# A change to a kernel

A Trainium2 kernel in raw Bass. Each change is traced through the code before it is run; then its result is given, and at the end why.

## The inputs

The reference program's inputs, by name, type and shape:

~~~text
x: float32 [4, 512, 128]
ctx_1024: float32 [4, 154, 128]
mask_SxS2_bk1: bool [512, 154]
mask_BxS2_bf0: bool [4, 154]
L0_attn_W_q: float32 [128, 128]
L0_attn_b_q: float32 [128]
L0_attn_W_k: float32 [128, 128]
L0_attn_b_k: float32 [128]
L0_attn_W_v: float32 [128, 128]
L0_attn_b_v: float32 [128]
L0_attn_W_o: float32 [128, 128]
L0_attn_b_o: float32 [128]
L0_xattn_Wq: float32 [128, 128]
L0_xattn_bq: float32 [128]
L0_xattn_Wk: float32 [128, 128]
L0_xattn_bk: float32 [128]
L0_xattn_Wv: float32 [128, 128]
L0_xattn_bv: float32 [128]
L0_xattn_Wo: float32 [128, 128]
L0_xattn_bo: float32 [128]
L0_ffn_Wg: float32 [8, 128]
L0_ffn_W1: float32 [8, 128, 512]
L0_ffn_b1: float32 [8, 512]
L0_ffn_W2: float32 [8, 512, 128]
L0_ffn_b2: float32 [8, 128]
L1_attn_Wq: float32 [128, 128]
L1_attn_bq: float32 [128]
L1_attn_Wk: float32 [128, 128]
L1_attn_bk: float32 [128]
L1_attn_Wv: float32 [128, 128]
L1_attn_bv: float32 [128]
L1_attn_Wo: float32 [128, 128]
L1_attn_bo: float32 [128]
L1_attn_rel_k: float32 [257, 8]
L1_attn_rel_v: float32 [257, 8]
L1_xattn_Wq: float32 [128, 128]
L1_xattn_bq: float32 [128]
L1_xattn_Wk: float32 [128, 128]
L1_xattn_bk: float32 [128]
L1_xattn_Wv: float32 [128, 128]
L1_xattn_bv: float32 [128]
L1_xattn_Wo: float32 [128, 128]
L1_xattn_bo: float32 [128]
L1_ffn_g1: float32 [128]
L1_ffn_g2: float32 [128]
L1_ffn_wq: float32 [128, 1024]
L1_ffn_wk: float32 [128, 256]
L1_ffn_wv: float32 [128, 256]
L1_ffn_wo: float32 [1024, 128]
L1_ffn_router_w: float32 [128, 8]
L1_ffn_router_b: float32 [8]
L1_ffn_w1: float32 [8, 128, 256]
L1_ffn_w2: float32 [8, 128, 256]
L1_ffn_w3: float32 [8, 256, 128]
~~~

## The kernel

This version passes the check below. Parts that the changes do not touch are left out, as marked.

~~~python
from contextlib import ExitStack
import concourse.bass as bass
from concourse import mybir
ALU = mybir.AluOpType
ACT = mybir.ActivationFunctionType
AX = mybir.AxisListType
F32 = mybir.dt.float32
BF16 = mybir.dt.bfloat16
P = 128
B = 4
S = 512
NT = S // P
H = 16
DK = P // H
KS = 154
KP = 160
NPER = KP // 32
HG = 4
NG4 = H // HG
GR = P // NG4
KW = 256
MASKED = -1e30
# ... lines 23 to 25 left out
E1, HID1 = 8, 512
E2, HID2 = 8, 256
CAP = B * S // 8
NTT = B * NT
REGION = 2560
NS = NTT + E1 - 1
XROWS = E1 * REGION + 24 * P
NZ = -(-XROWS // P // 4 // 4)
NXB = 6
HQ, HKV, KD = 16, 4, 64
NG = HQ // HKV
NU = S // DK
# ... lines 38 to 46 left out
ROWB = ["A_bk", "A_bv", "A_bo", "B_bv", "B_bo", "D_bv", "D_bo", "E_bv", "E_bo", "F_g1", "F_g2", "G_rb", "rank", "index"]
# ... lines 48 to 50 left out
class Chain:
    def __init__(self, eng, sem, per_turn):
        self.eng, self.sem, self.per_turn = eng, sem, per_turn
# ... lines 54 to 64 left out
    def wait(self, n):
        self.eng.wait_ge(self.sem, self.base + n)
    def end(self):
        assert self.n == self.per_turn, (self.n, self.per_turn)
def decoder(nc, t, out, last="G"):
# ... lines 70 to 72 left out
    with ctx:
        def sb(name, shape, dt=F32):
            return ctx.enter_context(nc.sbuf_tensor(name, shape, dt))
        def sem(name):
            return ctx.enter_context(nc.semaphore(name))
        ps = ctx.enter_context(nc.psum_tensor("ps", [P, 8, 512], F32))
# ... lines 79 to 84 left out
        row = {n: rowb[:, i, :] for i, n in enumerate(ROWB)}
        identb = sb("identb", [P, P], BF16)
        cpick = sb("cpick", [P, 2, P], BF16)
        cmask = sb("cmask", [P, 2, P], BF16)
        dec_row = sb("dec_row", [P, S])
        dec_col = sb("dec_col", [P, NT])
        vmask = sb("vmask", [P, NPER, GR])
# ... lines 92 to 95 left out
        rvcol = sb("rvcol", [P, 1])
        xmask = sb("xmask", [P, 2, KW], BF16)
        amask = sb("amask", [P, NT, KW], BF16)
        kmask = sb("kmask", [P, B, KW], BF16)
        sel = sb("sel", [P, NPER, P], BF16)
        xmaskT = sb("xmaskT", [P, NPER, KP], BF16)
        kcol = sb("kcol", [P, B, NPER])
        pcol = sb("pcol", [P, NPER])
        mt = sb("mt", [P, NT, P], BF16)
        mT = sb("mT", [P, S], BF16)
        rk = sb("rk", [P, RKW])
        rkc = sb("rkc", [P, 2])
# ... lines 108 to 115 stand in the diff
        fwq, fwk = (a.rearrange("p (m n) -> p m n", m=2) for a in (fwq, fwk))
        fwo, gw3 = (a.rearrange("p (m n) -> p m n", n=P) for a in (fwo, gw3))
        gw1, gw2 = (a.rearrange("p (e n) -> p e n", e=E2) for a in (gw1, gw2))
# ... lines 119 to 121 left out
        gwr = sb("gwr", [P, E2])
# ... lines 123 to 140 left out
        slot4 = sb("slot4", [P, NTT], mybir.dt.int32)
        rows4 = sb("rows4", [P, NS], mybir.dt.int32)
        expert4 = sb("expert4", [P, NS], mybir.dt.int32)
# ... lines 144 to 150 left out
        def cut(n):
            used[0] += n
            assert used[0] <= ARENA, used[0]
            return arena[:, used[0] - n:used[0]]
        b2all = arena[:, ARENA - E1 * P:ARENA].rearrange("p (e n) -> p e n", e=E1)
        s_const = [sem("s_const%d" % i) for i in range(5)]
        s_prep = sem("s_prep")
        s_zero = sem("s_zero")
        s_own = sem("s_own")
# ... lines 160 to 167 stand in the diff
        DH = dict(A=(0, 0), B=(0, 1), C=(0, 2), E=(1, 0), F=(1, 1), G=(1, 2))
        s_aq, s_akv, s_aqr, s_akvr, s_akvp, s_abd, s_aout, s_aao, s_aT, s_aTc = map(sem, (
# ... lines 170 to 172 left out
        XA["B"] = XA["E"] = {n: sem(f"s_x_{n}") for n in (
                "kv", "kt", "vrep", "kbd", "vs", "qp", "qt", "mask", "sc", "top", "mt", "mT", "mTc", "st", "exp", "pv", "o")}
# ... lines 175 to 189 left out
        amask_in, kmask_in = (cut(NT * KS).bitcast(mybir.dt.int32).rearrange("p (t k) -> p t k", k=KS) for _ in range(2))
        causal_in = cut(4 * P).rearrange("p (a n) -> p a n", n=P)
        assert used[0] <= X_END
        used[0] = X_END + NT * P
        xmask_in = cut(2 * KP).rearrange("p (t k) -> p t k", k=KP)
# ... lines 195 to 210 left out
                ins = nc.tensor.transpose(ps[:, 0, i * P:(i + 1) * P], src[:, i, :], c["ident"])
# ... lines 212 to 217 left out
        def dve_norm(dve, ch, b, k, keep=None, src=x, dst=xn):
# ... lines 219 to 260 left out
        def dve_residual(dve, ch, b, ph, g, src=x, dst=x):
# ... lines 262 to 265 left out
        def pe_A(pe, b):
            pe_X_context(pe, b, "B")
            pe_transpose(pe, b, "A")
            if b:
                pe.wait_ge(SC["seen"], b)
# ... lines 271 to 284 left out
            if b:
                pe.wait_ge(SC["slot"], b)
# ... lines 287 to 298 left out
        def act_A(act, b):
# ... lines 300 to 305 left out
            nc.scalar.copy(aoT[:, :], ps[:, 1, :]).then_inc(s_aTc, 1)
        def dve_A(dve, ch, b):
# ... lines 308 to 315 stand in the diff
            for z in range(2):
                dve.wait_ge(s_akv, b * NT + 2 * z + 2)
                o = ps[:, 2 + z, :].rearrange("p (a n) -> p a n", a=2)
                wide = lambda n: row[n].unsqueeze(1).to_broadcast([P, 2, P])
# ... lines 320 to 337 left out
            ch(nc.vector.reciprocal(TA["den"], TA["den"]))
            for i in range(NT):
                nc.vector.tensor_tensor(TA["ao"][:, i * P:(i + 1) * P].rearrange("p (h e) -> p h e", h=H),
                                        o[:, i, 0:P].rearrange("p (h e) -> p h e", h=H),
                                        den[:, i, :].unsqueeze(2).to_broadcast([P, H, DK]), ALU.mult).then_inc(s_aao, 1)
            nc.vector.tensor_tensor(bmask, amask[:, :, 0:KP], kmask[:, b:b + 1, 0:KP].to_broadcast([P, NT, KP]), ALU.min)\
                .then_inc(XA["B"]["mask"], 1)
            dve.wait_ge(XA["B"]["mask"], b + 1)
            ch(nc.vector.tensor_reduce(TX["open"], bmask[:, :, 0:KS], AX.X, ALU.max))
            ch(nc.vector.tensor_scalar(TX["gate"], TX["open"], MASKED / 2, None, ALU.is_gt))
            ch(nc.vector.reciprocal(TX["open"], TX["gate"]))
            ch(nc.vector.tensor_tensor(TX["gate"], TX["gate"], TX["open"], ALU.mult))
# ... lines 350 to 353 left out
        def pe_X_context(pe, b, k):
# ... lines 355 to 357 left out
            nc.tensor.matmul(ps[:, XBANK[k], 0:KP], w[k + "_k"], flat[:, 0:KP], start=True, stop=True).then_inc(s["kv"], 1)
# ... lines 359 to 362 left out
        def pe_X(pe, b, k):
# ... lines 364 to 366 left out
            mask = bmask if k == "B" else xmask
            pe.wait_ge(s["kbd"], both(k, b) + 1)
            pe.wait_ge(s["qt"], both(k, b) + 1)
            if k == "B":
                pe.wait_ge(s["mask"], both(k, b) + 1)
            def scores(n):
# ... lines 373 to 376 left out
                for g in range(NG4):
                    rows = slice(GR * g, GR * (g + 1))
# ... lines 379 to 387 left out
            def keys(j):
                for g in range(NG4):
# ... lines 390 to 392 left out
                    rows = slice(GR * g, GR * (g + 1))
                    nc.tensor.matmul(ps[:, n % 6, :], kbd[rows, j * P:(j + 1) * P], q_t[rows, :], start=True, stop=False,
                                     skip_group_check=True, tile_position=(GR * g, 0))
            def shift(j):
                for g in range(NG4):
                    rows = slice(GR * g, GR * (g + 1))
# ... lines 399 to 455 left out
        def act_X(act, b, k):
# ... lines 457 to 468 left out
            nc.scalar.copy(mT[:, :], ps[:, 4, :]).then_inc(s["mTc"], 1)
            if k == "B":
                act.wait_ge(s_flipped, NPER + 5)
            for n in range(NPER * NG4):
# ... lines 473 to 476 left out
                nc.scalar.activation(TX[f"pt{j % 2}{g}"], ps[:, n % 6, :], ACT.Exp, scale=scale,
                                     bias=kcol[:, b, j:j + 1] if k == "B" else pcol[:, j:j + 1]).then_inc(s["exp"], 1)
        def dve_X_values(dve, b, k):
            s = XA[k]
            dve.wait_ge(s["kv"], both(k, b) * 2 + 2)
            nc.vector.tensor_tensor(TX["vrep"].rearrange("p (a n) -> p a n", a=NPER),
                                    ps[:, XBANK[k] + 1:XBANK[k] + 3, :].rearrange("p a n -> p (a n)")[:, 0:NPER * P]
                                    .rearrange("p (a n) -> p a n", a=NPER),
                                    row[k + "_bv"].unsqueeze(1).to_broadcast([P, NPER, P]), ALU.add).then_inc(s["vrep"], 1)
        def dve_X(dve, ch, b, k):
            s = XA[k]
# ... lines 488 to 493 stand in the diff
            for n in range(NXH):
                i, hp, bank = n // 2, n % 2, 4 * (n % 2)
                dve.wait_ge(s["sc"], both(k, b) * NXH + n + 1)
                nc.vector.tensor_reduce(top_x[:, i, :, 2 * hp:2 * hp + 2],
                                        ps[:, bank:bank + NG4, 0:2 * KP].rearrange("p g (h k) -> p g h k", h=2)[:, :, :, 0:KS],
                                        AX.X, ALU.max).then_inc(s["top"], 1)
# ... lines 500 to 524 left out
        def pool_X(pool, b, k):
            s = XA[k]
            pool.wait_ge(s["kt"], both(k, b) + 1)
            nc.gpsimd.tensor_tensor(kbd.rearrange("p (h k) -> p h k", h=HG), TX["kt"].unsqueeze(1).to_broadcast([P, HG, KP]),
                                    m4.unsqueeze(2).to_broadcast([P, HG, KP]), ALU.mult).then_inc(s["kbd"], 1)
            pool.wait_ge(s["vrep"], both(k, b) + 1)
            nc.gpsimd.tensor_tensor(vs.rearrange("p j (g n) -> p j g n", g=NG4),
                                    TX["vrep"].rearrange("p (j g n) -> p j g n", j=NPER, g=NG4),
                                    vmask[:, :, :].unsqueeze(2).to_broadcast([P, NPER, NG4, GR]), ALU.mult).then_inc(s["vs"], 1)
# ... lines 534 to 537 left out
        def dve_first(ch, logits, best, oh, done=None, then=None):
# ... lines 539 to 546 left out
        SC = {n: sem("s_c_" + n) for n in ("gate", "seen", "oh", "rank", "slot", "zero", "sent", "count", "table", "w1", "tx", "xt", "h", "hs",
                                           "y", "yb")}
        SC_ld = [sem("s_c_ld%d" % i) for i in range(NXB)]
        SC_st = [sem("s_c_st%d" % i) for i in range(4)]
        SC_yg = [sem("s_c_yg%d" % i) for i in range(B)]
# ... lines 552 to 559 left out
        xs_d = nc.dram_tensor("xs_d", (XROWS, P), F32, kind="Internal").ap()
        mine = lambda a, b: a[:, b * NT:(b + 1) * NT]
        def pe_C_gate(pe, b):
# ... lines 563 to 565 left out
                                       start=True, stop=True)
            ins.then_inc(SC["gate"], 1)
        def pe_masks(pe):
            pe.wait_ge(SH[0]["xn"], turn("B", 0)[1] * NT + 1)
            pe.wait_ge(s_zero, 2)
            pe.wait_ge(s_prep, 4)
            for j in range(NPER):
                at = j * P % KP
                for i in range(NT):
                    ins = nc.tensor.matmul(ps[:, 2 + j, i * P:(i + 1) * P], amask[:, i, at:at + P], identb[:, :],
                                           start=True, stop=True)
                ins.then_inc(s_flip, 1)
            for j in range(NPER):
                at = j * P % KP
                nc.tensor.matmul(ps[:, j // 4, j % 4 * P:j % 4 * P + P], selw[:, j, :], identb[:, :], start=True, stop=True)
                o = ps[:, 7, j * KP:(j + 1) * KP] if j < 3 else ps[:, 1, P + (j - 3) * KP:P + (j - 2) * KP]
# ... lines 582 to 587 left out
        def act_masks(act):
            for j in (0, 2, 4):
                act.wait_ge(s_flip, j + 1)
                nc.scalar.copy(amaskT[:, j, :], ps[:, 2 + j, :]).then_inc(s_flipped, 1)
            act.wait_ge(s_flip, NPER + 1)
            nc.scalar.copy(sel[:, 0:4, :].rearrange("p a n -> p (a n)"), ps[:, 0, :]).then_inc(s_flipped, 1)
        def dve_masks(dve):
# ... lines 595 to 598 left out
            nc.vector.tensor_copy(sel[:, 4, :], ps[:, 1, 0:P]).then_inc(s_flipped, 1)
            flat = xmaskT[:, :, :].rearrange("p j n -> p (j n)")
# ... lines 601 to 619 stand in the diff
            act_transpose(act, b, "C")
        def dve_C_gate(dve, ch, b):
            dve_norm(dve, ch, b, "C", src=own_x(b), dst=own_xn(b))
        def dve_C_choose(dve, ch, b):
            dve.wait_ge(SC["gate"], b + 1)
            nc.vector.tensor_copy(clog, ps[:, 1, 0:NT * E1].rearrange("p (i e) -> p i e", i=NT)).then_inc(SC["seen"], 1)
            dve.wait_ge(SC["seen"], b + 1)
            dve_first(ch, clog, gs["m1"], mine(oh4, b), lambda ins: ins.then_inc(SC["oh"], 1))
        def pe_C_rank(pe, b):
            pe.wait_ge(SC["oh"], b + 1)
            if b:
                pe.wait_ge(SC["slot"], b)
            rank = ps[:, 7, 0:NT * E1]
            nc.tensor.matmul(rank, c["tri"], mine(oh4, b).rearrange("p i e -> p (i e)"), start=True, stop=False, skip_group_check=True)
# ... lines 634 to 640 left out
            ins.then_inc(SC["rank"], 1)
        def dve_C_slot(dve, ch, b):
            dve.wait_ge(SC["oh"], b + 1)
            ch(nc.vector.tensor_reduce(csum[:, :], mine(oh4, b).rearrange("p i e -> p e i"), AX.X, ALU.add))
            dve.wait_ge(SC["rank"], b + 1)
# ... lines 646 to 653 left out
            nc.vector.tensor_copy(mine(slot4, b), gs["top"][:, :]).then_inc(SC["slot"], 1)
        def pool_C_send(pool, b):
            pool.wait_ge(SC["slot"], b + 1)
            if b == 0:
                pool.wait_ge(SC["zero"], 16 * 4)
            for n in range(b * NT, (b + 1) * NT):
                nc.gpsimd.indirect_dma_start(xs_d, bass.IndirectOffsetOnAxis(ap=slot4[:, n:n + 1], axis=0), XN4[:, n, :], None)\
                    .then_inc(SC["sent"], 16)
# ... lines 662 to 670 left out
                nc.tensor.transpose(ps[:, s % 2, 0:P], XB[s % NXB], c["ident"]).then_inc(SC["tx"], 1)
# ... lines 672 to 712 left out
        def dve_tiles(ch, done):
            V = nc.vector
            index = row["index"]
# ... lines 716 to 734 left out
        def dve_C(dve, ch):
# ... lines 736 to 739 left out
            dve_tiles(ch, SC["table"])
            dve.wait_ge(SC["table"], 1)
            def copy(s):
                dve.wait_ge(SC["tx"], s + 1)
                if s >= 2:
                    dve.wait_ge(SC["h"], s - 1)
                V.tensor_copy(TC[f"xT{s % 2}"], ps[:, s % 2, 0:P]).then_inc(SC["xt"], 1)
            copy(0)
            copy(1)
            for s in range(NS):
# ... lines 750 to 755 left out
                V.tensor_tensor(TC[f"y{s % 4}"], ps[:, 4 + s % 2, 0:P], b2all[:, bass.ds(e, 1), :].rearrange("p o n -> p (o n)"),
                                ALU.add).then_inc(SC["yb"], 1)
        def dve_C_add(dve, ch, b):
            dve.wait_ge(SC_yg[b], 16 * NT)
# ... lines 760 to 762 left out
        def sp_C(sp):
            sp.wait_ge(SC["sent"], 16 * NTT)
            sp.wait_ge(SC["table"], 1)
            def load(s):
                r = sp.value_load(rows4[0:1, s:s + 1], min_val=0, max_val=XROWS - P)
                if s >= NXB:
                    sp.wait_ge(SC["tx"], s - NXB + 1)
                sp.dma_start(XB[s % NXB], xs_d[bass.ds(r, P), :]).then_inc(SC_ld[s % NXB], 16)
            for s in range(NXB):
                load(s)
            for s in range(NS):
                r = sp.value_load(rows4[0:1, s:s + 1], min_val=0, max_val=XROWS - P)
                sp.wait_ge(SC["yb"], s + 1)
                sp.dma_start(xs_d[bass.ds(r, P), :], TC[f"y{s % 4}"]).then_inc(SC_st[s % 4], 16)
                if s + NXB < NS:
                    load(s + NXB)
        def pool_C(pool):
            pool.wait_ge(SC["table"], 1)
            for s in range(NS):
# ... lines 782 to 784 left out
                nc.gpsimd.tensor_copy(TC[f"w{s % 2}"], cw1[:, bass.ds(e, 1), :].rearrange("p o n -> p (o n)")).then_inc(SC["w1"], 1)
            for z in range(4):
                pool.wait_ge(SC_st[z], 16 * len(range(z, NS, 4)))
            for n in range(NTT):
                nc.gpsimd.indirect_dma_start(YG[:, n, :], None, xs_d, bass.IndirectOffsetOnAxis(ap=slot4[:, n:n + 1], axis=0))\
                    .then_inc(SC_yg[n // NT], 16)
        SDq = [sem("s_d_ldq%d" % i) for i in range(2)]
        SD = {n: sem("s_d_" + n) for n in ("qsp", "ldk", "ldv", "kp", "kt", "qt", "v", "spill", "ld", "a", "rk", "rv", "sc", "max", "exp", "t", "pta",
                                           "ptv", "pv", "oex", "sum", "rin", "ee", "r", "yn", "y2", "yst", "ao", "at")}
        used[0] = 0
        NW = NU // 4
        QD = NU // 2
# ... lines 797 to 804 stand in the diff
        KT, VT = (tmp[:, :], q_t[:, :]), (xnT[:, :], xn[:, :, :].rearrange("p i n -> p (i n)"))
        QO = x[:, :, :].rearrange("p i n -> p (i n)")
# ... lines 807 to 814 left out
        q_s, k_s, v_s, x_s, y1_s, y2_s = (nc.dram_tensor(n, (B, P, S), F32, kind="Internal").ap()
                                          for n in ("q_s", "k_s", "v_s", "x_s", "y1_s", "y2_s"))
# ... lines 817 to 906 left out
        def sp_D_other(sp, b, g, halves=(0, 1)):
# ... lines 908 to 933 left out
        def pe_D(pe):
            def scores(Q):
# ... lines 936 to 951 left out
                for par in range(2):
                    for z in range(2):
# ... lines 954 to 956 left out
                        r0 = k0 - 8 * u + (RK0 if z == 0 else P)
# ... lines 958 to 966 left out
                    ins = nc.tensor.transpose(ps[:, TB[j % 2], i * P:(i + 1) * P], PB[k % 6][:, i * P:(i + 1) * P], c["ident"])
# ... lines 968 to 1045 left out
        def act_D(act):
# ... lines 1047 to 1053 left out
            def copy(k):
                Q, j = k // 4, k % 4
                act.wait_ge(SD["t"], k + 1)
                if Q >= 2:
                    act.wait_ge(SD["pv"], 4 * (Q - 1))
                if Q == 0:
                    act.wait_ge(SD["spill"], 48 * B)
                nc.scalar.copy(PT[:, Q % 2, j, :], ps[:, TB[0], :]).then_inc(SD["pta"], 1)
# ... lines 1062 to 1080 left out
        def dve_D(dve):
# ... lines 1082 to 1086 left out
            def copy(k):
                Q, j = k // 4, k % 4
                dve.wait_ge(SD["t"], k + 1)
                if Q >= 2:
                    dve.wait_ge(SD["pv"], 4 * (Q - 1))
                nc.vector.tensor_copy(PT[:, Q % 2, j, :], ps[:, TB[1], :]).then_inc(SD["ptv"], 1)
            def pick(Q):
# ... lines 1094 to 1209 left out
        own4, other4, x4 = (rv[:, i * B * S:(i + 1) * B * S] for i in range(3))
# ... lines 1211 to 1352 left out
        def act_F(act, b):
# ... lines 1354 to 1367 left out
            def copy(n, h):
                wd = (unit(n)[1] + 1) * P
                act.wait_ge(SF["t"], b * 2 * NUF + 2 * n + h + 1)
                if n == 0 and h == 0:
                    act.wait_ge(SF["qr"], b * NTQ + NTQ)
                if n >= 2:
                    act.wait_ge(SF["pv"], b * 2 * NUF + 2 * (n - 1))
                nc.scalar.copy(PTF[n % 2][h][:, 0:wd], ps[:, FTB[h], 0:wd]).then_inc(SF["ptc"], 1)
# ... lines 1376 to 1444 left out
        def pool_F(pool, b):
            for a in range(NTQ):
# ... lines 1447 to 1463 stand in the diff
            pe_transpose(pe, b, "G", yn4(b))
            for i in range(NT):
                ins = nc.tensor.matmul(ps[:, 7, i * E2:(i + 1) * E2], xnT[:, i * P:(i + 1) * P], gwr[:, :],
                                       start=True, stop=True)
            ins.then_inc(SG["gate"], 1)
# ... lines 1469 to 1471 left out
        def act_G_second(act, b):
            act.wait_ge(SG["d"], b + 1)
            nc.scalar.activation(gs["e2"][:, :], gs["t1"][:, :], ACT.Exp).then_inc(SG["e2"], 1)
        def dve_G_gate(dve, ch, b):
# ... lines 1476 to 1478 left out
            dve.wait_ge(SG["gate"], b + 1)
# ... lines 1480 to 1485 left out
            dve_first(ch, junk, gs["m2"], ohk[:, :, 1, :], lambda ins: ins.then_inc(SG["oh"], 1),
                      lambda: V.tensor_tensor(gs["t1"][:, :], gs["m2"][:, :], gs["m1"][:, :], ALU.subtract).then_inc(SG["d"], 1))
        def pe_G_count(pe, b):
            pe.wait_ge(SG["oh"], b + 1)
            if b:
                pe.wait_ge(SG["pick"], b)
            cum = ps[:, 7, 64:64 + NT * CE]
            nc.tensor.matmul(cum, c["tri"], TG["oh"], start=True, stop=False, skip_group_check=True)
# ... lines 1494 to 1500 left out
            ins.then_inc(SG["cum"], 1)
        def dve_G_seen(dve, b):
            dve.wait_ge(SG["cum"], b + 1)
            nc.vector.tensor_copy(TG["cum"], ps[:, 7, 64:64 + NT * CE]).then_inc(SG["seen"], 1)
        def dve_G_pick(dve, ch, b):
            V = nc.vector
            lg, oh1, oh2, pos, junk = (gt[n][:, :, :] for n in ("logit", "oh1", "oh2", "pos", "junk"))
            S_ = {n: a[:, :] for n, a in gs.items()}
            ohk = TG["oh"].rearrange("p (i k e) -> p i k e", i=NT, k=2)
            cum = TG["cum"].rearrange("p (i k e) -> p i k e", i=NT, k=2)
            dve.wait_ge(SG["e2"], b + 1)
# ... lines 1512 to 1514 left out
            dve.wait_ge(SG["seen"], b + 1)
# ... lines 1516 to 1520 left out
            idx = row["index"][:, 0:E2].unsqueeze(1).to_broadcast([P, NT, E2])
            V.tensor_reduce(S_["t1"], oh1, AX.X, ALU.add)
            V.tensor_reduce(S_["t2"], oh2, AX.X, ALU.add)
            V.tensor_tensor(pos, oh1, idx, ALU.mult)
            ch(V.tensor_tensor(lg, oh2, idx, ALU.mult))
            V.tensor_reduce(S_["a1"], pos, AX.X, ALU.add)
            V.tensor_reduce(S_["a2"], lg, AX.X, ALU.add)
            V.tensor_tensor(S_["cy"], S_["s1"], S_["t1"], ALU.mult)
            ch(V.tensor_tensor(S_["cz"], S_["s2"], S_["t2"], ALU.mult))
# ... lines 1530 to 1536 stand in the diff
                ins = V.scalar_tensor_tensor(xo4(b)[:, i, :], yn4(b)[:, i, :], gs["cz"][:, i:i + 1], xo4(b)[:, i, :], ALU.mult, ALU.add)
            ch(ins)
        GB = 5
        def pe_G_rank(pe, b):
            pe.wait_ge(SG["pick"], b + 1)
            if b:
                pe.wait_ge(SG["slot"], b)
            rank = ps[:, GB, 0:NT * E2]
            nc.tensor.matmul(rank, c["tri"], mine(oh4, b).rearrange("p i e -> p (i e)"), start=True, stop=False, skip_group_check=True)
# ... lines 1546 to 1552 left out
            ins.then_inc(SG["rank"], 1)
        def dve_G_slot(dve, ch, b):
            pos = gt["pos"][:, :, :]
            ch(nc.vector.tensor_reduce(csum[:, :], mine(oh4, b).rearrange("p i e -> p e i"), AX.X, ALU.add))
            dve.wait_ge(SG["rank"], b + 1)
# ... lines 1558 to 1561 left out
            ch(nc.vector.tensor_tensor(pos, ps[:, GB, 0:NT * E2].rearrange("p (i e) -> p i e", i=NT),
                                       base8[:, :].unsqueeze(1).to_broadcast([P, NT, E2]), ALU.add))
            ch(nc.vector.tensor_tensor(pos, pos, mine(oh4, b), ALU.mult))
            ch(nc.vector.tensor_reduce(gs["top"][:, :], pos, AX.X, ALU.add))
# ... lines 1566 to 1574 stand in the diff
            pe.wait_ge(SG["table"], 1)
            def flip(s):
# ... lines 1577 to 1583 stand in the diff
                pe.wait_ge(SC["xt"], NS + s + 1)
                if s >= 2:
                    pe.wait_ge(SG["p"], s - 1)
                for j in range(2 * NC2):
                    ins = nc.tensor.matmul(ps[:, 2 + j // NC2 + 2 * (s % 2), j % NC2 * P:j % NC2 * P + P],
                                           TG[f"w{s % 2}"][:, j * P:(j + 1) * P], TG[f"xT{s % 2}"], start=True, stop=True)
                ins.then_inc(SC["h"], 1)
                return e
            def result(s, e):
                pe.wait_ge(SC["hs"], NS * NC1 + s + 1)
                if s >= 2:
                    pe.wait_ge(SC["yb"], NS + s - 1)
# ... lines 1596 to 1609 left out
        def act_G(act):
            nc.scalar.activation(warm[:, 19:20], c["ones"][:, 0:1], ACT.Gelu)
            def linear(s):
                act.wait_ge(SC["h"], NS + s + 1)
# ... lines 1614 to 1619 stand in the diff
                if s >= 2:
                    act.wait_ge(SC["y"], NS + s - 1)
# ... lines 1622 to 1627 stand in the diff
            dve_tiles(ch, SG["table"])
            def copy(s):
                dve.wait_ge(SC["tx"], NS + s + 1)
                if s >= 2:
                    dve.wait_ge(SC["h"], NS + s - 1)
                V.tensor_copy(TG[f"xT{s % 2}"], ps[:, s % 2, 0:P]).then_inc(SC["xt"], 1)
            def product(s):
# ... lines 1635 to 1637 left out
                dve.wait_ge(SG["a"], s + 1)
                V.tensor_tensor(TG[f"p{s % 2}"], ps[:, 2 + 2 * (s % 2), 0:HID2], TG[f"a{s % 2}"], ALU.mult).then_inc(SG["p"], 1)
            copy(0)
            copy(1)
            product(0)
            for s in range(NS):
                if s + 2 < NS:
                    copy(s + 2)
                if s + 1 < NS:
                    product(s + 1)
# ... lines 1648 to 1689 stand in the diff
                  ["fwq", "fwk", "fwv", "fwo", "gwr", "gw1", "gw2", "gw3"]]
        CAUSAL_IN = {f"causal{h}{z}": (HALVES[h], HALVES[z], slice(z, 4, 2)) for h in range(2) for z in range(2)}
        GROUPS[1] += list(CAUSAL_IN)
        NR = ROWB.index("B_bo") + 1
        HEAD_IN = dict(rowb_a=t["rowb"][0:NR].unsqueeze(0).to_broadcast([P, NR, P]),
# ... lines 1695 to 1697 left out
                       xmask_in=t["xmask_in"][:, 0:2, :])
# ... lines 1699 to 1708 left out
        def _(sp):
# ... lines 1710 to 1716 left out
            def load_group(names, landed):
                for name in names:
# ... lines 1719 to 1731 left out
                    sp.dma_start(dst[tuple(slice(None) for _ in dst.shape)], src).then_inc(landed, 16)
# ... lines 1733 to 1737 left out
            for z in range(4):
                zero = xs_d.rearrange("(p r) d -> p (r d)", p=P).rearrange("p (r d) -> p r d", d=S)
                sp.dma_start(zero[:, z * NZ:min((z + 1) * NZ, XROWS // P // 4), :],
                             onehot[:, :, :].rearrange("p i n -> p (i n)").unsqueeze(1)
                             .to_broadcast([P, min((z + 1) * NZ, XROWS // P // 4) - z * NZ, S])).then_inc(SC["zero"], 16)
# ... lines 1743 to 1756 left out
            sp.dma_start(rot[:, :, :], t["rot"]).then_inc(s_const[4], 16)
            for b in range(B):
                sp_D1(sp, b)
            for b in range(B - 1):
# ... lines 1761 to 1770 stand in the diff
            pe.wait_ge(s_prep, 1)
            for b in range(B):
# ... lines 1773 to 1777 left out
                if b == 0:
                    pe.wait_ge(s_const[2], 16 * len(GROUPS[2]))
                pe_C_gate(pe, b)
            pe_C(pe)
            for b in range(B):
                pe_D0(pe, b)
            pe.wait_ge(SD["rk"], 2)
            pe_D(pe)
            pe.wait_ge(s_const[4], 16 * (len(GROUPS[4]) + 1))
            for b in range(B):
                pe_D1(pe, b)
                pe_X(pe, b, "E")
                pe_F(pe, b)
                pe_G_gate(pe, b)
# ... lines 1792 to 1795 left out
        def _(act):
            act.wait_ge(s_const[0], 16 * len(GROUPS[0]))
# ... lines 1798 to 1805 left out
            act.wait_ge(s_const[3], 16 * len(GROUPS[3]))
# ... lines 1807 to 1815 left out
        def _(dve):
            dve.wait_ge(s_const[0], 16 * len(GROUPS[0]))
            nc.vector.tensor_copy(identb[:, :], c["ident"]).then_inc(s_prep, 1)
            dve.wait_ge(s_zero, 1)
            nc.vector.tensor_reduce(m4, c["block"].rearrange("p (g h d) -> p h g d", g=4, h=4)[:, :, :, 0], AX.X, ALU.add)\
                .then_inc(s_prep, 1)
            nc.vector.tensor_reduce(m8, c["block"].rearrange("p (z i d) -> p i z d", z=2, i=DK)[:, :, :, 0], AX.X, ALU.add)\
                .then_inc(s_prep, 1)
            ch = Chain(dve, SH[0]["ch"], 0)
            ch.turn(0)
            for b in range(B):
# ... lines 1827 to 1830 left out
                if b == 0:
                    dve.wait_ge(s_const[1], 16 * len(GROUPS[1]))
                    ch(nc.vector.tensor_scalar(base8[:, :], row["index"][:, 0:E1], float(REGION), 1.0, ALU.mult, ALU.subtract))
                    ch(nc.vector.tensor_tensor(before8[:, :, :], row["index"][:, 0:E1].unsqueeze(2).to_broadcast([P, E1, E1]),
                                               row["index"][:, 0:E1].unsqueeze(1).to_broadcast([P, E1, E1]), ALU.is_ge))
            dve.wait_ge(s_const[2], 16 * len(GROUPS[2]))
# ... lines 1837 to 1839 left out
            dve.wait_ge(s_const[3], 16 * len(GROUPS[3]))
            for z in range(2):
                half = slice(64 * z, 64 * z + 64)
                nc.vector.tensor_tensor(rvd[half, :], rvc[half, z, :], rmask[half, 0:64:DK], ALU.mult).then_inc(s_prep, 1)
                nc.vector.tensor_scalar(rk[half, :], rk[half, :], rkc[half, z:z + 1], None, ALU.subtract).then_inc(SD["rk"], 1)
            dve.wait_ge(s_prep, 8)
            nc.vector.tensor_reduce(rvcol[:, 0:1], rvd, AX.X, ALU.add).then_inc(s_prep, 1)
            dve_D(dve)
# ... lines 1848 to 1853 stand in the diff
                dve_F(dve, ch, b)
                dve_G_gate(dve, ch, b)
# ... lines 1856 to 1860 left out
        def _(pool):
            pool.wait_ge(s_const[0], 16 * len(GROUPS[0]))
            nc.gpsimd.memset(onehot[:, :, :], 0.0)
# ... lines 1864 to 1871 stand in the diff
                                              vmask[:, :, 0:GR:DK].unsqueeze(2).to_broadcast([P, NPER, NG4, HG]), ALU.subtract)
            ins.then_inc(s_zero, 1)
            pool.wait_ge(s_prep, 3)
            for b in range(B):
# ... lines 1876 to 1878 left out
                if 1 <= b <= 2:
                    pool.wait_ge(s_const[3], 16 * len(GROUPS[3]))
                    pool.wait_ge(XA["B"]["mt"], b + 1)
                    part = rv[:, (b - 1) * RVZ:b * RVZ].rearrange("p (t d) -> p t d", d=DK)
                    nc.gpsimd.tensor_tensor(part, part, rvc[:, b - 1, :].unsqueeze(1).to_broadcast([P, RKW, DK]), ALU.subtract)\
# ... lines 1884 to 1889 stand in the diff
                pool_X(pool, b, "E")
                if b:
# ... lines 1892 to 1894 left out
            pool_G(pool)
# ... lines 1896 to 1923 left out
    vec.update(F_g1=g["L1_ffn_g1"], F_g2=g["L1_ffn_g2"], G_rb=rb, rank=(E1 - r).astype(f), index=r.astype(f))
# ... lines 1925 to 1991 left out
~~~

## The check

Each version is built for the chip and then run in the instruction-level simulator with its race detector on. The run must end, and the outputs must be finite and agree with the reference within bounds. A version can fail by a data race, a semaphore race, a deadlock, NaN or inf, wrong values, a read of memory that it has not written, or a refusal by the build. The simulator fills memory that was never written with NaN and refuses most reads of bytes that still belong to an earlier tile.

## Change 1, to the kernel above

~~~diff
--- before.py
+++ after.py
@@ -108,8 +108,9 @@
         rvc = sb("rvc", [P, 2, DK])
         rv = sb("rv", [P, RVS * DK])
         cwg = sb("cwg", [P, E1])
-        cw1 = sb("cw1", [P, E1, HID1])
-        cw2 = sb("cw2", [P, E1 * HID1 // P, P])
+        cw = sb("cw", [P, 2 * E1 * HID1])
+        cw1 = cw[:, 0:E1 * HID1].rearrange("p (e n) -> p e n", e=E1)
+        cw2 = cw[:, E1 * HID1:2 * E1 * HID1].rearrange("p (m n) -> p m n", n=P)
         LATE = [2 * HQ * KD, 2 * HKV * KD, HKV * KD, HQ * KD // P * P, E2 * HID2, E2 * HID2, E2 * HID2 // P * P]
         late = sb("late", [P, sum(LATE)])
         fwq, fwk, fwv, fwo, gw1, gw2, gw3 = (late[:, sum(LATE[:i]):sum(LATE[:i + 1])] for i in range(len(LATE)))
@@ -160,8 +161,6 @@
         s_flip = sem("s_flip")
         s_flipped = sem("s_flipped")
         SH = [{n: sem(f"s_{n}{i}") for n in ("x", "ctx", "xn", "var", "root", "tr", "xT", "ch", "wo")} for i in range(2)]
-        s_store = sem("s_store")
-        s_xout = sem("s_xout")
         NLN = (3, NX3)
         NNORM = (3, [0, 1, 3, 4][NX3])
         NWO = (2, 1 + (NX3 > 0))
@@ -308,8 +307,6 @@
             dve_norm(dve, ch, b, "A", src=xin)
             if b:
                 dve_C_choose(dve, ch, b - 1)
-            else:
-                dve_prepare(dve)
             dve_X_values(dve, b, "B")
             v1 = TA["v1"].rearrange("p (a n) -> p a n", a=NT)
             nc.vector.memset(v1[:, :, P:AW], 1.0)
@@ -488,6 +485,7 @@
             y = own_x(b) if k == "B" else x
             dve_norm(dve, ch, b, k, src=y)
             if k == "B" and b == 0:
+                dve_prepare(dve)
                 dve_masks(dve)
             if k == "E" and b:
                 dve_G_seen(dve, b - 1)
@@ -601,19 +599,21 @@
             nc.vector.tensor_copy(flat[:, 0:3 * KP], ps[:, 7, 0:3 * KP]).then_inc(s_flipped, 1)
             nc.vector.tensor_copy(flat[:, 3 * KP:5 * KP], ps[:, 1, P:P + 2 * KP]).then_inc(s_flipped, 1)
             nc.vector.tensor_copy(kcol[:, :, :].rearrange("p b j -> p (b j)"), ps[:, 1, 480:480 + B * NPER]).then_inc(s_flipped, 1)
+        def pool_prepare(pool):
+            pool.wait_ge(s_const[1], 16 * len(GROUPS[1]))
+            nc.gpsimd.tensor_copy(xmask[:, :, 0:KP], xmask_in)
+            nc.gpsimd.tensor_copy(xmask[:, :, KP:KW], xmask_in[:, :, 0:KW - KP])
+            for mask, given in ((amask, amask_in), (kmask, kmask_in)):
+                nc.gpsimd.memset(mask[:, :, KS:KP], MASKED)
+                nc.gpsimd.tensor_scalar(mask[:, :, 0:KS], given[:, :, :], MASKED, None, ALU.mult)
+                ins = nc.gpsimd.tensor_scalar(mask[:, :, KP:KW], given[:, :, 0:KW - KP], MASKED, None, ALU.mult)
+            ins.then_inc(s_prep, 1)
+            nc.gpsimd.tensor_copy(cpick[:, :, :], causal_in[:, 0:2, :])
+            nc.gpsimd.tensor_copy(cmask[:, :, :], causal_in[:, 2:4, :]).then_inc(s_prep, 1)
         def dve_prepare(dve):
             dve.wait_ge(s_const[1], 16 * len(GROUPS[1]))
-            nc.vector.tensor_copy(xmask[:, :, 0:KP], xmask_in)
-            nc.vector.tensor_copy(xmask[:, :, KP:KW], xmask_in[:, :, 0:KW - KP])
-            for mask, given in ((amask, amask_in), (kmask, kmask_in)):
-                nc.vector.memset(mask[:, :, KS:KP], MASKED)
-                nc.vector.tensor_scalar(mask[:, :, 0:KS], given[:, :, :], MASKED, None, ALU.mult)
-                ins = nc.vector.tensor_scalar(mask[:, :, KP:KW], given[:, :, 0:KW - KP], MASKED, None, ALU.mult)
-            ins.then_inc(s_prep, 1)
-            nc.vector.tensor_copy(cpick[:, :, :], causal_in[:, 0:2, :])
-            nc.vector.tensor_copy(cmask[:, :, :], causal_in[:, 2:4, :])
-            nc.vector.tensor_reduce(pcol[:, :], vmask[:, :, :], AX.X, ALU.max).then_inc(s_prep, 1)
-            dve.wait_ge(s_prep, 5)
+            nc.vector.tensor_reduce(pcol[:, :], vmask[:, :, :], AX.X, ALU.max).then_inc(s_own, 1)
+            dve.wait_ge(s_own, 2)
             nc.vector.tensor_scalar(pcol[:, :], pcol[:, :], 1.0, -MASKED, ALU.subtract, ALU.mult).then_inc(s_prep, 1)
         def act_C_gate(act, b):
             act_root(act, b, "C")
@@ -797,8 +797,8 @@
         GW = P // 4
         PT = cut(2 * 4 * S).rearrange("p (q j n) -> p q j n", q=2, j=4)
         ALL = [cut(2 * QD * GW).rearrange("p (z u h i) -> p z u h i", z=2, u=QD, h=4) for _ in range(2)]
-        AI = [a.rearrange("p (u n) -> p u n", u=QD) for a in (cw1[:, :, :].rearrange("p e n -> p (e n)"),
-                                                            cw2[:, :, :].rearrange("p e n -> p (e n)"))]
+        AI = [a.rearrange("p (u n) -> p u n", u=QD) for a in (cw[:, 0:E1 * HID1],
+                                                            cw[:, E1 * HID1:2 * E1 * HID1])]
         yraw = cut(2 * S)
         PB = [cut(S) for _ in range(4)] + [rot[:, 3, :], aoT[:, :]]
         E1R, E2R = rot[:, 0, :], rot[:, 1:3, :].rearrange("p a n -> p (a n)")
@@ -1447,17 +1447,21 @@
                 pool.wait_ge(SF["qm"], b * 2 * NTQ + 2 * a + 2)
                 nc.gpsimd.tensor_tensor(TF["q%d" % a], TF["t%d" % (a % 2)], TF["u%d" % (a % 2)], ALU.add)\
                     .then_inc(SF["qr"], 1)
-        SG = {n: sem("s_g_" + n) for n in ("gate", "d", "e2", "oh", "cum", "seen", "pick", "rank", "slot", "count", "table", "a", "p")}
+        SG = {n: sem("s_g_" + n) for n in ("gate", "d", "e2", "oh", "cum", "seen", "pick", "rank", "slot", "count", "table", "a", "p", "zero", "idx")}
         ld_c, st_c = ([len(range(z, NS, n)) for z in range(n)] for n in (NXB, 4))
         NC2 = HID2 // P
         used[0] = 0
-        XBG = [cut(P) for _ in range(NXB)]
+        GW4 = 2 * P + 2
+        G4 = cw[:, 0:NTT * GW4].rearrange("p (t n) -> p t n", n=GW4)
+        XBG = [cut(GW4) for _ in range(NXB)]
+        gidx = sb("g_idx", [P, 4], mybir.dt.int32)
+        gs_d = nc.dram_tensor("gs_d", (XROWS, GW4), F32, kind="Internal").ap()
+        out_rows = out.rearrange("b s d -> (b s) d")
         TG = dict(**{f"xT{z}": cut(P) for z in range(2)}, **{f"w{z}": cut(2 * HID2) for z in range(2)},
                   **{n + str(z): cut(HID2) for n in "aph" for z in range(2)}, **{f"y{z}": cut(P) for z in range(4)})
         TG.update(oh=sb("g_oh", [P, NT * 2 * E2])[:, :], cum=sb("g_cum", [P, NT * 2 * E2])[:, :], sum=sb("g_sum", [P, 2 * E2])[:, :])
-        cy4 = sb("g_cy", [P, NTT])
-        tiles_of = lambda a, b: a[:, b * S:(b + 1) * S].rearrange("p (i n) -> p i n", i=NT)
-        yn4, xo4, yg4 = (lambda b, a=a: tiles_of(a, b) for a in (own4, x4, other4))
+        yn4, xo4 = (lambda b, k=k: G4[:, b * NT:(b + 1) * NT, k * P:(k + 1) * P] for k in range(2))
+        cy4 = lambda b: G4[:, b * NT:(b + 1) * NT, 2 * P]
         gw12 = late[:, sum(LATE[:4]):sum(LATE[:6])].rearrange("p (m e n) -> p m e n", m=2, e=E2)
         CE = 2 * E2
         def pe_G_gate(pe, b):
@@ -1530,7 +1534,7 @@
             V.tensor_tensor(S_["a1"], S_["a1"], S_["a2"], ALU.max)
             V.tensor_tensor(S_["m1"], S_["s1"], S_["cy"], ALU.subtract)
             V.tensor_tensor(S_["m2"], S_["s2"], S_["cz"], ALU.subtract)
-            ch(V.tensor_tensor(mine(cy4, b), S_["cy"], S_["cz"], ALU.add))
+            ch(V.tensor_tensor(cy4(b), S_["cy"], S_["cz"], ALU.add))
             ch(V.tensor_tensor(S_["cz"], S_["m1"], S_["m2"], ALU.add))
             V.tensor_tensor(mine(oh4, b), idx, S_["a1"].unsqueeze(2).to_broadcast([P, NT, E2]), ALU.is_equal).then_inc(SG["pick"], 1)
             for i in range(NT):
@@ -1566,9 +1570,11 @@
             nc.vector.tensor_copy(mine(slot4, b), gs["top"][:, :]).then_inc(SG["slot"], 1)
         def pool_G_send(pool, b):
             pool.wait_ge(SG["slot"], b + 1)
-            for n in range(NT):
-                nc.gpsimd.indirect_dma_start(xs_d, bass.IndirectOffsetOnAxis(ap=slot4[:, b * NT + n:b * NT + n + 1], axis=0),
-                                             yn4(b)[:, n, :], None).then_inc(SC["sent"], 16)
+            if b == 0:
+                pool.wait_ge(SG["zero"], 16 * 4)
+            for n in range(b * NT, b * NT + NT):
+                nc.gpsimd.indirect_dma_start(gs_d, bass.IndirectOffsetOnAxis(ap=slot4[:, n:n + 1], axis=0),
+                                             G4[:, n, :], None).then_inc(SC["sent"], 16)
         def pe_G(pe):
             pe.wait_ge(SG["slot"], B)
             nc.tensor.matmul(ps[:, 0, 0:E2], c["ones"], carry[:, :], start=True, stop=True).then_inc(SG["count"], 1)
@@ -1577,7 +1583,7 @@
                 pe.wait_ge(SC_ld[s % NXB], 16 * (ld_c[s % NXB] + s // NXB + 1))
                 if s >= 2:
                     pe.wait_ge(SC["xt"], NS + s - 1)
-                nc.tensor.transpose(ps[:, s % 2, 0:P], XBG[s % NXB], c["ident"]).then_inc(SC["tx"], 1)
+                nc.tensor.transpose(ps[:, s % 2, 0:P], XBG[s % NXB][:, 0:P], c["ident"]).then_inc(SC["tx"], 1)
             def hidden(s):
                 e = nc.tensor.value_load(expert4[0:1, s:s + 1], min_val=0, max_val=E2 - 1)
                 pe.wait_ge(SC["w1"], NS + s + 1)
@@ -1614,6 +1620,15 @@
                 if s >= 2:
                     act.wait_ge(SG["p"], s - 1)
                 nc.scalar.copy(TG[f"a{s % 2}"], ps[:, 3 + 2 * (s % 2), 0:HID2]).then_inc(SG["a"], 1)
+            def weights(s):
+                e = act.value_load(expert4[0:1, s:s + 1], min_val=0, max_val=E2 - 1)
+                if s >= 2:
+                    act.wait_ge(SC["h"], NS + s - 1)
+                nc.scalar.copy(TG[f"w{s % 2}"].rearrange("p (m n) -> p m n", m=2),
+                               gw12[:, :, bass.ds(e, 1), :].rearrange("p m o n -> p m (o n)")).then_inc(SC["w1"], 1)
+            act.wait_ge(SG["table"], 1)
+            weights(0)
+            weights(1)
             linear(0)
             for s in range(NS):
                 act.wait_ge(SG["p"], s + 1)
@@ -1622,6 +1637,8 @@
                 nc.scalar.activation(TG[f"h{s % 2}"], TG[f"p{s % 2}"], ACT.Gelu).then_inc(SC["hs"], 1)
                 if s + 1 < NS:
                     linear(s + 1)
+                if s + 2 < NS:
+                    weights(s + 2)
         def dve_G(dve, ch):
             V = nc.vector
             dve.wait_ge(SG["count"], 1)
@@ -1648,42 +1665,39 @@
                 dve.wait_ge(SC["y"], NS + s + 1)
                 if s >= 4:
                     dve.wait_ge(SC_st[s % 4], 16 * (st_c[s % 4] + s // 4))
-                V.tensor_copy(TG[f"y{s % 4}"], ps[:, 6 + s % 2, 0:P]).then_inc(SC["yb"], 1)
-            for b in range(B):
-                dve.wait_ge(SC_yg[b], 2 * 16 * NT)
-                for i in range(NT):
-                    ins = V.scalar_tensor_tensor(xo4(b)[:, i, :], yg4(b)[:, i, :], cy4[:, b * NT + i:b * NT + i + 1], xo4(b)[:, i, :],
-                                                 ALU.mult, ALU.add)
-                ins.then_inc(s_xout, 1)
+                V.scalar_tensor_tensor(TG[f"y{s % 4}"], ps[:, 6 + s % 2, 0:P], XBG[s % NXB][:, 2 * P:2 * P + 1],
+                                       XBG[s % NXB][:, P:2 * P], ALU.mult, ALU.add).then_inc(SC["yb"], 1)
         def sp_G(sp):
             sp.wait_ge(SC["sent"], 2 * 16 * NTT)
             sp.wait_ge(SG["table"], 1)
-            def load(s):
+            for s in range(NS):
                 r = sp.value_load(rows4[0:1, s:s + 1], min_val=0, max_val=XROWS - P)
                 if s >= NXB:
-                    sp.wait_ge(SC["tx"], NS + s - NXB + 1)
-                sp.dma_start(XBG[s % NXB], xs_d[bass.ds(r, P), :]).then_inc(SC_ld[s % NXB], 16)
-            for s in range(NXB):
-                load(s)
+                    sp.wait_ge(SC["yb"], NS + s - NXB + 1)
+                    sp.wait_ge(SG["idx"], s - NXB + 1)
+                sp.dma_start(XBG[s % NXB], gs_d[bass.ds(r, P), :]).then_inc(SC_ld[s % NXB], 16)
+            for z in range(4):
+                sp.wait_ge(SC_st[z], 16 * 2 * st_c[z])
+        def pool_G_zero(pool):
+            zero = kmask[:, :, :].rearrange("p b n -> p (b n)").bitcast(F32)[:, 0:GW4]
+            nc.gpsimd.memset(zero, 0.0).then_inc(s_own, 1)
+            pool.wait_ge(s_own, 3)
+            rows = gs_d.rearrange("(p r) d -> p r d", p=P)
+            for z in range(4):
+                r0, r1 = z * XROWS // P // 4, (z + 1) * XROWS // P // 4
+                nc.gpsimd.dma_start(rows[:, r0:r1, :], zero.unsqueeze(1).to_broadcast([P, r1 - r0, GW4])).then_inc(SG["zero"], 16)
+        def pool_G(pool):
             for s in range(NS):
-                r = sp.value_load(rows4[0:1, s:s + 1], min_val=0, max_val=XROWS - P)
-                sp.wait_ge(SC["yb"], NS + s + 1)
-                sp.dma_start(xs_d[bass.ds(r, P), :], TG[f"y{s % 4}"]).then_inc(SC_st[s % 4], 16)
-                if s + NXB < NS:
-                    load(s + NXB)
-        def pool_G(pool):
-            pool.wait_ge(SG["table"], 1)
-            for s in range(NS):
-                e = nc.gpsimd.value_load(expert4[0:1, s:s + 1], min_val=0, max_val=E2 - 1)
-                if s >= 2:
-                    pool.wait_ge(SC["h"], NS + s - 1)
-                nc.gpsimd.tensor_copy(TG[f"w{s % 2}"].rearrange("p (m n) -> p m n", m=2),
-                                      gw12[:, :, bass.ds(e, 1), :].rearrange("p m o n -> p m (o n)")).then_inc(SC["w1"], 1)
-            for z in range(4):
-                pool.wait_ge(SC_st[z], 16 * 2 * st_c[z])
-            for n in range(NTT):
-                nc.gpsimd.indirect_dma_start(yg4(n // NT)[:, n % NT, :], None, xs_d,
-                                             bass.IndirectOffsetOnAxis(ap=slot4[:, n:n + 1], axis=0)).then_inc(SC_yg[n // NT], 16)
+                pool.wait_ge(SC_ld[s % NXB], 16 * (ld_c[s % NXB] + s // NXB + 1))
+                if s >= 4:
+                    pool.wait_ge(SC_st[s % 4], 16 * (st_c[s % 4] + s // 4))
+                nc.gpsimd.tensor_scalar(gidx[:, s % 4:s % 4 + 1], XBG[s % NXB][:, 2 * P + 1:GW4], 2.0 * B * S, None, ALU.add)\
+                    .then_inc(SG["idx"], 1)
+                pool.wait_ge(SG["idx"], s + 1)
+                pool.wait_ge(SC["yb"], NS + s + 1)
+                nc.gpsimd.indirect_dma_start(out_rows, bass.IndirectOffsetOnAxis(ap=gidx[:, s % 4:s % 4 + 1], axis=0),
+                                             TG[f"y{s % 4}"], None, bounds_check=B * S - 1, oob_is_err=False)\
+                    .then_inc(SC_st[s % 4], 16)
         block = ctx.enter_context(nc.Block())
         GROUPS = [["sqc_a", "sqw_a", "sqc_b", "sqw_b", "rowb_a", "colb", "dec_row", "dec_col"],
                   ["vmask", "amask_in", "kmask_in", "xmask_in", "rowb_b"], ["sqw_c", "cwg", "cw1", "cw2", "b2all"], ["rmask", "rk0", "rk1", "rkc0", "rkc1", "rv0", "rv1", "rvc"],
@@ -1761,10 +1775,6 @@
                 sp.wait_ge(XA["E"]["kv"], (B + b) * 2 + 2)
                 load_ctx(b + 1, 1)
             sp_G(sp)
-            for b in range(B):
-                sp.wait_ge(s_xout, b + 1)
-                sp.dma_start(out[b:b + 1].rearrange("o (t p) d -> p (o t) d", p=P), xo4(b)).then_inc(s_store, 16)
-            sp.wait_ge(s_store, B * 16)
         @block.tensor
         def _(pe):
             pe.wait_ge(s_const[0], 16 * len(GROUPS[0]))
@@ -1848,6 +1858,9 @@
             dve.wait_ge(s_const[4], 16 * (len(GROUPS[4]) + 1))
             ch = Chain(dve, SH[1]["ch"], 0)
             ch.turn(0)
+            ch(nc.vector.tensor_reduce(rvcol[:, 0:1], c["tri"], AX.X, ALU.add))
+            ch(nc.vector.tensor_scalar(rvcol[:, 0:1], rvcol[:, 0:1], -1.0, float(P - 2 * B * S), ALU.mult, ALU.add))
+            ch(nc.vector.tensor_scalar(G4[:, :, 2 * P + 1], row["index"][:, 0:NTT], float(P), rvcol[:, 0:1], ALU.mult, ALU.add))
             for b in range(B):
                 dve_D1(dve, ch, b)
                 dve_X(dve, ch, b, "E")
@@ -1864,8 +1877,7 @@
             nc.gpsimd.memset(ohsum[:, :], 0.0).then_inc(s_zero, 1)
             nc.gpsimd.memset(selw, 0.0)
             nc.gpsimd.memset(mt[:, :, :], 0.0).then_inc(s_own, 1)
-            pool.wait_ge(s_own, 1)
-            pool.wait_ge(s_const[1], 16 * len(GROUPS[1]))
+            pool_prepare(pool)
             for z in range(2):
                 ins = nc.gpsimd.tensor_tensor(selw.rearrange("p j (g n) -> p j g n", g=NG4)[:, :, :, z * HG:(z + 1) * HG],
                                               onehot[:, 0:NG4, 0:HG].unsqueeze(1).to_broadcast([P, NPER, NG4, HG]),
@@ -1884,6 +1896,7 @@
                         .then_inc(SD["rv"], 1)
             pool_C_send(pool, B - 1)
             pool_C(pool)
+            pool_G_zero(pool)
             pool_D(pool)
             for b in range(B):
                 pool_D1(pool, b)
~~~

### Trace

1. Hunks in order, with what each touches.
 - `cw1`/`cw2` become views of one buffer `cw`.
 - `s_store` and `s_xout` are removed.
 - `dve_prepare` leaves `dve_A` and goes into `dve_X`, before `dve_masks`.
 - The mask preparation moves to the new `pool_prepare` on GpSimd, incrementing `s_prep` twice. `pcol` stays on VectorE, now with `s_own`.
 - `AI` views `cw`.
 - G gains `G4` (a view of `cw`), `XBG` of 258 columns, `gidx`, `gs_d`, and semaphores `zero` and `idx`. `cy4` becomes column 256 of `G4`.
 - `pool_G_send` scatters whole `G4` rows. The transpose reads `XBG[...][:, 0:P]`.
 - ScalarE copies the `TG` weights.
 - VectorE fuses the final combine, and GpSimd scatters to `out`.
 - SP loses the output stores.
 - VectorE fills column 257 of `G4`.
 - GpSimd loses `pool.wait_ge(s_own, 1)` and gains `pool_G_zero`.

2. Space. `XBG` takes 6*258 = 1548 words. Then 256 + 1024 + 1536 + 512 gives 4876 arena words in total. `PT` alone cuts 4096 from the same arena, and each `ALL` cuts 2*32*32 = 2048, so at least 8192 words exist. `G4` needs 16*258 = 4128 of the 8192 words in `cw`. Both fit.

3. Index column. With inclusive `tri` (the `- 1` in `base8` agrees with an inclusive rank), row p sums to 128-p. The next operation gives -(128-p) + 128 - 4096 = p - 4096. Column 257 holds 128*tile + p - 4096. GpSimd adds `2.0 * B * S` = 4096, giving the token row. A zeroed padding row gives 4096, above the bound 2047, and `oob_is_err=False` drops it. The three operations are chained through `ch`. Values are below 2^24, so fp32 is exact.

4. G pipeline, slots.
 - At s=0, GpSimd waits for `SC_ld[0]`, writes `gidx` column 0, waits for `idx` 1 and `yb` NS+1, then scatters `y0`.
 - At s=4, both GpSimd (for `gidx`) and VectorE (for `y0`) wait for `SC_st[0]` at 16*(st_c+1), the completion of scatter 0.
 - At s=6, SP waits for `yb` NS+1 and `idx` 1 before reloading `XBG[0]`. The PE transpose precedes that `yb` through `xt`, `h`, `y`.
 - At the end SP waits for `16 * 2 * st_c[z]` on every z. No slot is reused early.

5. Does ScalarE deadlock on its weights? `weights(0)` and `weights(1)` come before `linear(0)`. In trip s, `linear(s+1)` uses the weights already loaded, and `weights(s+2)` waits for `h` NS+s+1, which PE produced before `linear(s)` could run. No cycle. The fused VectorE operation has one PSUM tensor, one SBUF tensor and a `[P, 1]` scalar, which is legal.

6. Zero fill. `kmask` is 1024 bf16 = 512 fp32 words, and 258 are viewed. The memset increments `s_own` to 3 and GpSimd waits for 3 before its DMA. XROWS/P = 184, so four quarters of 46 rows cover it. `pool_G_send` at b=0 waits for 64 on `zero`. This closes. Last readers of `AI` before `G4` is written are in omitted lines.

7. `s_own`. Pool's `mt` memset gives 1, and VectorE's first `pcol` operation gives the other. `dve.wait_ge(s_own, 2)` needs both. The third increment comes after `pool_C`, which waits for a table that VectorE makes later, so it cannot stand in.

8. `s_prep`, before the change. The increments shown are VectorE's: `identb` 1, `m4` 2, `m8` 3, masks 4, causal copies with `pcol` 5, final `pcol` 6, two `rvd` halves 8, then `rvcol`. A threshold named one definite increment. After the change the total is the same: 3 from VectorE, 2 from GpSimd, 1 from `pcol`, 2 from `rvd`. `dve.wait_ge(s_prep, 8)` still means all. The moved `dve_prepare` keeps `pcol` behind VectorE's first three.

9. Are the first five increments ordered across the two engines? GpSimd runs its memsets, increments `s_zero` to 1, and in `pool_prepare` waits only for `s_const[1]` before its two `s_prep` increments. VectorE waits for `s_const[0]`, makes `identb`, waits for `s_zero` 1, then makes `m4` and `m8`. No line makes `pool_prepare` wait for VectorE. The Trainium skill's architecture page states that engines run in parallel and synchronise only through semaphores.

10. Take the threshold `pool.wait_ge(s_prep, 3)`. It formerly meant `identb`, `m4`, `m8`. Now `identb` plus GpSimd's own two increments make 3 while `m4` is unfinished. Its purpose is visible in `pool_X`: `kbd` is made with `m4.unsqueeze(2)`, after only `s["kt"]`. The producer of `kt` is omitted, but the context matmul is issued before PE's transpose of A, and nothing shown makes it depend on `m4`.

11. `pe.wait_ge(s_prep, 1)` has the same defect: GpSimd's mask increment can meet it in place of `identb`. `pe.wait_ge(s_prep, 4)` in `pe_masks` could miss one of the five, though `s_zero` 2 and `xn` add ordering, and an omitted earlier wait in PE may cover it. The waits for 1 and 3 stand as shown.

12. `bmask` on VectorE reads `amask` and `kmask`, now written by GpSimd, and the printed part of `dve_A` adds no wait. A PE wait for the causal masks, in omitted lines, could order it through the attention results. This stays undecided. So does the arena space under `amask_in`, which GpSimd now reads while VectorE goes on to `dve_X_values`: the layout is omitted.

13. Removed `pool.wait_ge(s_own, 1)`. It stood between the memsets of `onehot` and `selw` and the `selw` operation that reads the first and rewrites the second. Both sides are GpSimd and each core touches its own partitions, so the GPSIMD page's stale-read warning about different cores does not apply. Whether the race detector wants that wait is not settled by the code, so this is a second, weaker suspicion.

14. Weighing. The final-phase rewrite traces clean. The strongest fault is early: one semaphore counted by two unordered engines while thresholds 1 and 3 expect only VectorE's increments. It holds independently of the values a lucky schedule gives. Behind it come the possible data races on `m4`, `bmask` and the arena. The forecast is a semaphore race on `s_prep`.

Verdict before the run: it fails with a semaphore race (chance of passing: 22 in 100).

### Result

The version failed with a semaphore race.

~~~text
SemaphoreRace: Pool (I-26556) increments semaphore 105:s_prep from 3 to 4 and is not ordered after PE (I-1455)'s wait for it >= 1, which can be met by DVE (I-21231) (incremented it to 1) and also by this update: on hardware the wait may pass after either.
~~~

## Trying a fix

Steps 9 and 11 found it: Pool's `s_prep` increment, here from 3 to 4, is unordered after `identb`, which PE's wait for 1 needs. A repair must put Pool's two behind VectorE's three. The printed gaps of steps 12 and 13 are closed too.

~~~diff
--- before.py
+++ after.py
@@ -308,4 +308,6 @@
             if b:
                 dve_C_choose(dve, ch, b - 1)
+            else:
+                dve.wait_ge(s_prep, 5)
             dve_X_values(dve, b, "B")
             v1 = TA["v1"].rearrange("p (a n) -> p a n", a=NT)
@@ -601,4 +603,5 @@
             nc.vector.tensor_copy(kcol[:, :, :].rearrange("p b j -> p (b j)"), ps[:, 1, 480:480 + B * NPER]).then_inc(s_flipped, 1)
         def pool_prepare(pool):
+            pool.wait_ge(s_prep, 3)
             pool.wait_ge(s_const[1], 16 * len(GROUPS[1]))
             nc.gpsimd.tensor_copy(xmask[:, :, 0:KP], xmask_in)
@@ -1878,4 +1881,5 @@
             nc.gpsimd.memset(selw, 0.0)
             nc.gpsimd.memset(mt[:, :, :], 0.0).then_inc(s_own, 1)
+            pool.wait_ge(s_own, 1)
             pool_prepare(pool)
             for z in range(2):
~~~

Pool's increments become 4 and 5, after VectorE's 1 to 3. VectorE waits for 5 before `dve_X_values`, `bmask` and its sixth increment, so masks and staging space are ordered. No cycle arises: VectorE's first three need only constants and `s_zero` 1, which Pool gives earlier. The wait on `s_own` precedes VectorE's increment of it. The remaining risk is a second fault in the large rewrite of G or under left-out lines. Chance of passing: 66 in 100.

The patched version stopped with an error in the simulator.

~~~text
RuntimeError: Attempt to update semaphore #177 s_c_st0 in software dma but it must start at 0 and instead its value is 96
~~~

### A second try, on top of the first

The run passed the reported `s_prep` race; the first cause held, and a fault it hid now shows. Semaphore 177, `s_c_st0`, stands at 96 when a software DMA must increment it, and the message demands that it start at 0. NS is 16 + 8 - 1 = 23. In `sp_C`, SP stores tiles 0, 4, 8, 12, 16 and 20 on `SC_st[0]`, six times 16, or 96. Change 1 moved G's stores from SP to GpSimd's indirect scatter and kept `SC_st`; the other three share the slip. Four semaphores that only software DMAs increment would serve G. `SC_yg` supplies them without new ones: C's gathers leave each at 16 * NT, VectorE waits for that, and the change removed G's gathers. Every G wait needs base NT in place of `st_c`.

~~~diff
--- before.py
+++ after.py
@@ -1668,5 +1668,5 @@
                 dve.wait_ge(SC["y"], NS + s + 1)
                 if s >= 4:
-                    dve.wait_ge(SC_st[s % 4], 16 * (st_c[s % 4] + s // 4))
+                    dve.wait_ge(SC_yg[s % 4], 16 * (NT + s // 4))
                 V.scalar_tensor_tensor(TG[f"y{s % 4}"], ps[:, 6 + s % 2, 0:P], XBG[s % NXB][:, 2 * P:2 * P + 1],
                                        XBG[s % NXB][:, P:2 * P], ALU.mult, ALU.add).then_inc(SC["yb"], 1)
@@ -1681,5 +1681,5 @@
                 sp.dma_start(XBG[s % NXB], gs_d[bass.ds(r, P), :]).then_inc(SC_ld[s % NXB], 16)
             for z in range(4):
-                sp.wait_ge(SC_st[z], 16 * 2 * st_c[z])
+                sp.wait_ge(SC_yg[z], 16 * (NT + st_c[z]))
         def pool_G_zero(pool):
             zero = kmask[:, :, :].rearrange("p b n -> p (b n)").bitcast(F32)[:, 0:GW4]
@@ -1694,5 +1694,5 @@
                 pool.wait_ge(SC_ld[s % NXB], 16 * (ld_c[s % NXB] + s // NXB + 1))
                 if s >= 4:
-                    pool.wait_ge(SC_st[s % 4], 16 * (st_c[s % 4] + s // 4))
+                    pool.wait_ge(SC_yg[s % 4], 16 * (NT + s // 4))
                 nc.gpsimd.tensor_scalar(gidx[:, s % 4:s % 4 + 1], XBG[s % NXB][:, 2 * P + 1:GW4], 2.0 * B * S, None, ALU.add)\
                     .then_inc(SG["idx"], 1)
@@ -1701,5 +1701,5 @@
                 nc.gpsimd.indirect_dma_start(out_rows, bass.IndirectOffsetOnAxis(ap=gidx[:, s % 4:s % 4 + 1], axis=0),
                                              TG[f"y{s % 4}"], None, bounds_check=B * S - 1, oob_is_err=False)\
-                    .then_inc(SC_st[s % 4], 16)
+                    .then_inc(SC_yg[s % 4], 16)
         block = ctx.enter_context(nc.Block())
         GROUPS = [["sqc_a", "sqw_a", "sqc_b", "sqw_b", "rowb_a", "colb", "dec_row", "dec_col"],
~~~

`SC_yg` is only ever incremented by GpSimd's DMAs, and the kernel before the change already reused it in G. Tile 0 lifts it from 64 to 80, which tile 4 awaits; SP's last waits ask for 64 plus 16 per store. C's waits for 64 lie before any G increment. No semaphore is added. The remaining risk is the scatter itself: its dropped padding rows, the index arithmetic, or a race in G not reached yet. Chance of passing: 76 in 100.

The patched version passed the check.

The run confirms that the software DMA error is gone and that the race on `s_prep` no longer stops the check; the patched version was not run on a chip. The patch cures both faults and keeps GpSimd's mask work and the fused store. It adds order: Pool waits for `s_prep` 3 before the mask work, and VectorE waits for `s_prep` 5 before `dve_X_values`. The wait for 5 and the restored `s_own` wait were not tested alone, so their need is not proven. What shares the staging space stands in left-out lines, so the first try's claim about it rests on them. That try's "must" is too strong: a separate semaphore for Pool's two increments, with the waits for them moved to it, would also keep them out of the wait for 1.

## Why change 1 failed

An increment that a `wait_ge` did not count is safe when it is ordered after that wait or after all the increments that the wait counted. Before the change VectorE's program order gave this: every printed `s_prep` increment was its own.

The second fault has its own rule. The Trainium skill's page on DMA says that a DMA's semaphore should be dedicated and must be 0 at its first DMA use. The simulator asks this of software DMA. `SC_yg` meets it although it stands at 64 when G begins, because its first use, in C, was already a software DMA. Before the change SP alone, in the printed lines, incremented `SC_st`.

On a chip, nothing printed orders Pool's two `s_prep` increments after `identb` or `m4`; the Trainium skill says engines synchronise only through semaphores. `pool.wait_ge(s_prep, 3)` could pass before `m4`. Whether that order ever occurs depends on timing not run, so harm is unclear.

The trace in hindsight. Steps 8 to 11 decided the first result. The recounts hold: 4876 arena words, 4128 of 8192 in `cw`, 184 rows as four times 46, and eight `s_prep` increments before that of `rvcol`. The result settles step 11's wait for 1; step 10's wait for 3 is not named by the message. Steps 10, 11 and 12 leaned on left-out lines and said so.

Step 4 counted the thresholds on `SC_st` but did not ask which kind of DMA had incremented it before, so step 14's clean final phase missed the second fault. Steps 12 and 13 stay open: the patched version adds a wait for each, and the only run without these waits stopped on the `s_prep` race. Step 3 did not test the reuse of `rvcol`; the patched version keeps that reuse and passed.

To carry over. When work with its increments moves to another engine, list every wait on that semaphore and check that each threshold can still be met only by the increments it was written for. For a software DMA, check also that its semaphore stands at 0 when a software DMA first increments it.
